# A change to a kernel

A Trainium2 kernel in raw Bass. Each change is traced through the code before it is run; then its result is given, and at the end why.

## The inputs

From the reference program:

~~~python
kernel_name = 'mk_conv_preact_d1_conv_nhwc32_7d4a07'
~~~

The reference program's inputs, by name, type and shape:

~~~text
x: float32 [128, 224, 32, 32]
L0_conv_Wq: float32 [224, 224]
L0_conv_Wk: float32 [224, 224]
L0_conv_Wv: float32 [224, 224]
L0_conv_Wo: float32 [224, 224]
L0_conv_bo: float32 [224]
L0_conv_pos_emb: float32 [1, 1, 8, 16, 16]
L0_conv_scale: float32 [1]
~~~

## The kernel

This version passes the check below. Lines that stand in the diff are not repeated here, as marked.

~~~python
from contextlib import ExitStack
import concourse.bass as bass
from concourse import mybir
from concourse.alu_op_type import AluOpType as ALU
ACT = mybir.ActivationFunctionType
AX = mybir.AxisListType
F32 = mybir.dt.float32
F32R = mybir.dt.float32r
I32 = mybir.dt.int32
F16 = mybir.dt.float16
B, C, HH, WW = 128, 224, 32, 32
WS = 8
NW = HH // WS
TOK = HH * WW
CH, CP = 2, C // 2
HEADS = 8
D = C // HEADS
DP = 32
HG = 2
HPG = HEADS // HG
WIN = NW * NW
PAIRS = 4
TILE = 128
T2 = 2
STEPS = B * TOK // (T2 * TILE)
HALVES = STEPS // 2
HTOK = TOK // 2
G = 16
GROUP_N = C * HH * (WW // G)
EPS = 1e-5
MASK = -1e30
X_SCALE = 16.0
# ... lines 33 to 41 stand in the diff
LOOP_AT = 4
ROUNDS = (STEPS - LOAD_LEAD - LOOP_AT) // PERIOD
LOOP_END = LOOP_AT + ROUNDS * PERIOD
LAST = STEPS + STORE_LAG - 2
def build(nc, x, wq, wk, wv, wo, bo, pos, scale, out):
    ctx = ExitStack()
    with ctx:
        def sb(name, shape, dt=F32):
            return ctx.enter_context(nc.sbuf_tensor(name, shape, dt))
        def sem(name):
            return ctx.enter_context(nc.semaphore(name))
        x_sb = sb("x_sb", [CP, XBUFS, CH, TOK])
        sq = sb("sq", [CP, CH, TOK])
        part = sb("part", [CP, CH, 2 * G])
        st = sb("st", [CP, 2 * G])
        var = sb("var", [CP, G])
        mean_w = sb("mean_w", [CP, WW])
        guess = sb("guess", [CP, G], I32)
        rstd = sb("rstd", [CP, G])
        half_var = sb("half_var", [CP, G])
        three_halves = sb("three_halves", [CP, G])
        newton = sb("newton", [CP, G])
        rstd_t = sb("rstd_t", [CP, TILE])
        xc = sb("xc", [CP, CH, HTOK])
        xn = sb("xn", [CP, CH, HTOK])
        xhi = sb("xhi", [CP, 2, CH, HTOK], F16)
        xlo = sb("xlo", [CP, 2, CH, HTOK], F16)
        q_cut = sb("q_cut", [128, HG, 2, HTOK], F16)
# ... lines 70 to 81 stand in the diff
        wqk_f = sb("wqk_f", [CP, CH, 2 * 256])
        wqk = sb("wqk", [CP, 2, CH, 2 * 256], F16)
        wv_f = sb("wv_f", [CP, CH, C])
        wv_s = sb("wv_s", [CP, 2, CH, C], F16)
        wo_f = sb("wo_f", [128, HG, C])
        wo_s = sb("wo_s", [128, 2, HG, C], F32R)
        bo_sb = sb("bo_sb", [CP, CH])
        scale_sb = sb("scale_sb", [128, 1])
        w_max = sb("w_max", [128, 3])
        w_top = sb("w_top", [128, 3])
        w_pow = sb("w_pow", [128, 3], I32)
        alpha = sb("alpha", [128, 3], I32)
        unscale = sb("unscale", [128, 3])
        s_scale = sb("s_scale", [128, 1])
        pos_f = sb("pos_f", [128, HG, 32])
# ... lines 97 to 116 stand in the diff
        w_scaled = sem("w_scaled")
        w_hi = sem("w_hi")
        w_lo = sem("w_lo")
        summed_x = sem("summed_x")
        squared = sem("squared")
        totals = sem("totals")
        stats = sem("stats")
        refined = sem("refined")
        rstd_ready = sem("rstd_ready")
        centred = sem("centred")
        normed = sem("normed")
        x_hi = sem("x_hi")
        x_lo = sem("x_lo")
# ... lines 130 to 142 stand in the diff
        exped = sem("exped")
# ... lines 144 to 150 stand in the diff
        o_kept = sem("o_kept")
        o_hi = sem("o_hi")
        o_lo = sem("o_lo")
        projected = sem("projected")
        final = sem("final")
        STAT_OPS = 8
        NEWTON = 3
        ROOT_OPS = 4 * NEWTON
        def wait(eng, s, n, i, per_round):
            if isinstance(i, int):
                if n > 0:
                    eng.wait_ge(s, n)
            else:
                assert n > 0
                eng.wait_ge(s, n + i * per_round)
        def rounds(eng, step):
            for t in range(FIRST, LOOP_AT):
                step(t, 0)
            with eng.Fori(0, ROUNDS) as i:
                for t in range(LOOP_AT, LOOP_AT + PERIOD):
                    step(t, i)
            for t in range(LOOP_END, LAST + 1):
                step(t, 0)
        def per_step(eng, s, g, i, each=1):
            wait(eng, s, each * (g + 1), i, each * PERIOD)
        def per_half(eng, s, h, i, each=1):
# ... lines 177 to 182 stand in the diff
        def half_at(t, lead):
            h, r = divmod(t + lead, 2)
            return h if r == 0 and 0 <= h < HALVES else None
        def is_step(g):
# ... lines 187 to 192 stand in the diff
                engine.tensor_tensor(
                    xc[:, ch, :].rearrange("p (r nh w) -> p nh r w", nh=NW, w=WW),
                    x_sb[:, b % XBUFS, ch].rearrange("p (nh r w) -> p nh r w", nh=NW, r=WS)[:, :, hh * 4:hh * 4 + 4, :],
                    mean_w[:, :].unsqueeze(1).unsqueeze(1).broadcast_to((CP, NW, WS // 2, WW)),
                    ALU.subtract).then_inc(centred, 1)
        block = ctx.enter_context(nc.Block())
        @block.sync
        def _(sp):
            sp.wait_ge(zeroed, 8)
            n_w = 0
            def load_weights(dst, src):
                sp.dma_start(dst, src).then_inc(weights_loaded, 16)
            for kind, w in ((0, wq), (1, wk)):
                for ch in range(CH):
                    load_weights(wqk_f[:, ch, kind * 256:kind * 256 + 256].rearrange("p (h d) -> p h d", d=DP)[:, :, 0:D],
                                 w[ch * CP:(ch + 1) * CP, :].rearrange("p (h d) -> p h d", d=D))
                    n_w += 1
            for ch in range(CH):
                load_weights(wv_f[:, ch, :], wv[ch * CP:(ch + 1) * CP, :])
                n_w += 1
            for hg in range(HG):
                for h in range(HPG):
                    row = (hg * HPG + h) * D
                    load_weights(wo_f[h * DP:h * DP + D, hg, :], wo[row:row + D, :])
                    n_w += 1
                for h in range(HPG):
                    for a in range(2):
                        p0 = h * 32 + a * WIN
                        load_weights(pos_f[p0:p0 + WIN, hg, a * WIN:(a + 1) * WIN], pos[0, 0, hg * HPG + h])
                        n_w += 1
            sp.dma_start(bo_sb[:, :], bo.rearrange("(ch p) -> p ch", p=CP),
                         allow_slow_non_contiguous=True).then_inc(weights_loaded, 16)
            load_weights(scale_sb[:, :], scale.partition_broadcast(128))
            assert n_w + 2 == N_WEIGHTS
            def step(t, i):
                b = image_at(t, -STORE_LAG)
                if b is not None:
                    per_step(sp, final, 4 * b + 3, i, CH)
                    sp.dma_start(out[b + i * XBUFS].rearrange("(ch p) y z -> p ch (y z)", p=CP) if isinstance(i, int)
# ... lines 232 to 243 stand in the diff
                    sp.dma_start(x_sb[:, b % XBUFS],
# ... lines 245 to 250 stand in the diff
        @block.tensor
        def _(pe):
            def split_product(dst, w_parts, x_parts, chunks):
                n = 0
                for a, c in PASSES:
                    for ch in range(chunks):
                        last = nc.tensor.matmul(dst, w_parts(a, ch), x_parts(c, ch),
                                                start=(n == 0), stop=(n == 3 * chunks - 1))
                        n += 1
                return last
            x_parts = (xhi, xlo)
            o_parts = (ohi, olo)
            def project_qk(u, j, i):
                h, hg = divmod(u, 2)
# ... lines 265 to 366 stand in the diff
            rounds(pe, step)
# ... lines 368 to 392 stand in the diff
                h = half_at(t, SPLIT_LEAD)
                if h is not None:
                    per_half(act, normed, h, i)
                    per_half(act, qk_done, h - 2, i, 4)
                    per_step(act, v_done, 2 * (h - 2) + 1, i)
                    nc.scalar.activation(xhi[:, h % 2], xn[:, :, :], ACT.Copy).then_inc(x_hi, 1)
                b = image_at(t, SQ_LEAD)
                if b is not None:
                    wait(act, x_loaded[b % XBUFS], 16 * (b // XBUFS + 1), i, 16)
                    per_image(act, summed_x, b - 1, i, 2 * CH)
                    nc.scalar.activation(sq[:, 0, :], x_sb[:, b % XBUFS, 0], ACT.Square).then_inc(squared, 1)
                if is_step(t):
                    per_step(act, shifted, t, i)
                    nc.scalar.activation(sc[:, t % 2], sc[:, t % 2], ACT.Exp).then_inc(exped, 1)
# ... lines 407 to 416 stand in the diff
                if is_step(u):
                    keep_qk(u, 1, i)
                if is_step(t - 1):
# ... lines 420 to 434 stand in the diff
            nc.vector.memset(wqk_f[:, :, :], 0.0).then_inc(zeroed, 1)
            nc.vector.memset(x_scale[:, :], X_SCALE).then_inc(zeroed, 1)
            nc.vector.memset(wo_f[:, :, :], 0.0).then_inc(zeroed, 1)
            nc.vector.memset(pos_f[:, :, :], MASK).then_inc(zeroed, 1)
            nc.vector.memset(ones[:, :], 1.0).then_inc(zeroed, 1)
            nc.vector.memset(three_halves[:, :], 1.5).then_inc(zeroed, 1)
            nc.vector.memset(q_bd[:, :, :, :, :, :].rearrange("p a b c d e -> p (a b c d e)").bitcast(F32), 0.0).then_inc(zeroed, 1)
            nc.vector.memset(w_max[:, :], 0.0).then_inc(zeroed, 1)
            dve.wait_ge(zeroed, 8)
            dve.wait_ge(weights_loaded, 16 * N_WEIGHTS)
            for n, w in enumerate((wqk_f[:, :, 0:256], wqk_f[:, :, 256:512], wv_f[:, :, :])):
                nc.vector.tensor_reduce(w_max[0:CP, n:n + 1], w, AX.XY, ALU.max,
                                        apply_absolute_value=True).then_inc(w_absmax, 1)
            dve.wait_ge(w_allmax, 1)
            n_factor = 0
            def factor(ins):
                nonlocal n_factor
                n_factor += 1
                ins.then_inc(w_factor, 1)
                dve.wait_ge(w_factor, n_factor)
            exponent = 0x7F800000
            factor(nc.vector.tensor_scalar(w_top[:, :], w_top[:, :], 2.0 ** -100, None, ALU.max))
            factor(nc.vector.tensor_scalar(w_pow[:, :], w_top[:, :].bitcast(I32), exponent, None, ALU.bitwise_and))
            factor(nc.vector.tensor_scalar(alpha[:, :], w_pow[:, :], -1.0, float((254 - 1) << 23), ALU.mult, ALU.add))
            factor(nc.vector.tensor_scalar(unscale[:, :], w_pow[:, :].bitcast(F32), 0.125, None, ALU.mult))
            factor(nc.vector.tensor_tensor(s_scale[:, :], unscale[:, 0:1], unscale[:, 1:2], ALU.mult))
            factor(nc.vector.tensor_tensor(s_scale[:, :], s_scale[:, :], scale_sb[:, :], ALU.mult))
            factors = alpha[:, :].bitcast(F32)
            for n, (w, parts) in enumerate(((wqk_f[:, :, 0:256], CP), (wqk_f[:, :, 256:512], CP), (wv_f[:, :, :], CP))):
                nc.vector.tensor_scalar(w, w, factors[0:parts, n:n + 1], None, ALU.mult).then_inc(w_scaled, 1)
            nc.vector.tensor_scalar(wo_f[:, :, :], wo_f[:, :, :], unscale[:, 2:3], None, ALU.mult).then_inc(w_scaled, 1)
            dve.wait_ge(w_hi, 3)
            nc.vector.tensor_copy(pos_sb[:, :, :, :], pos_f[:, :, :].unsqueeze(2).broadcast_to((128, HG, PAIRS, 32))).then_inc(pos_ready, 1)
            dve.wait_ge(pos_ready, 1)
            for parts, full in ((wqk, wqk_f), (wv_s, wv_f), (wo_s, wo_f)):
                nc.vector.tensor_tensor(parts[:, 1], full[:, :, :], parts[:, 0], ALU.subtract).then_inc(w_lo, 1)
            def keep_qk(u, j, i):
                h, hg = divmod(u, 2)
# ... lines 473 to 482 stand in the diff
                make().then_inc(stats, 1)
# ... lines 484 to 490 stand in the diff
                yield lambda: nc.vector.tensor_tensor(var[:, :], var[:, :], msq, ALU.add)
                yield lambda: nc.vector.tensor_scalar(var[:, :], var[:, :], 0.0, EPS, ALU.max, ALU.add)
# ... lines 493 to 508 stand in the diff
                b = g // 4
                if ch == 0:
                    per_step(dve, projected, g, i)
# ... lines 512 to 518 stand in the diff
                if b is None:
                    return
                if ch == 0:
                    wait(dve, x_loaded[b % XBUFS], 16 * (b // XBUFS + 1), i, 16)
                    per_image(dve, totals, b - 1, i)
                nc.vector.tensor_reduce(part[:, ch, 0:G], x_sb[:, b % XBUFS, ch].rearrange(by_group, g=G, w=WW // G),
                                        AX.XY, ALU.add).then_inc(summed_x, 1)
            def group_squares(b, ch, i):
                if b is None:
                    return
                wait(dve, squared, CH * b + ch + 1, i, CH * XBUFS)
# ... lines 530 to 550 stand in the diff
                todo = []
                b_stat = image_at(t, STAT_LEAD)
                if b_stat is not None:
                    per_half(dve, centred, 2 * b_stat - 1, i, CH)
                    per_image(dve, rstd_ready, b_stat - 1, i)
                    todo = list(enumerate(stat_ops(b_stat, i)))
                def small():
                    if todo:
                        if todo[0][0] == 0:
                            per_image(dve, totals, b_stat, i)
                        stat_op(b_stat, i, *todo.pop(0))
                group_sums(image_at(t, RSQ_LEAD), 1, i)
                h = half_at(t, CENTRE_LEAD)
                if h is not None and h % 2 == 0:
                    per_image(dve, stats, h // 2, i, STAT_OPS)
                    per_half(dve, normed, h - 1, i)
                    centre(nc.vector, h, i)
                h = half_at(t, NORM_LEAD)
                if h is not None:
                    per_half(dve, x_hi, h - 1, i)
                    per_half(dve, x_lo, h - 1, i)
                    per_half(dve, centred, h, i, CH)
                    per_image(dve, rstd_ready, h // 2, i)
                    nc.vector.tensor_tensor(
                        xn[:, :, :].rearrange("p ch (r c n) -> p (ch r) c n", c=WS, n=WIN),
                        xc[:, :, :].rearrange("p ch (r n c) -> p (ch r) c n", c=WS, n=WIN),
                        rstd_t[:, :].rearrange("p (c n) -> p c n", n=WIN).unsqueeze(1).broadcast_to((CP, CH * WS // 2, WS, WIN)),
                        ALU.mult).then_inc(normed, 1)
                small()
                if is_step(t):
                    per_step(dve, exped, t, i)
                    nc.vector.reduce_sum(sm[:, t % 2], rows, axis=AX.X).then_inc(row_sum, 1)
                small()
                if is_step(t):
                    per_step(dve, row_sum, t, i)
                    nc.vector.reciprocal(rs[:, t % 2], sm[:, t % 2]).then_inc(inverted, 1)
                small()
# ... lines 588 to 605 stand in the diff
                n = 0
                y = guess[:, :].bitcast(F32)
                for k in range(NEWTON):
                    for make in (lambda: nc.gpsimd.tensor_tensor(newton[:, :], y, y, ALU.mult),
                                 lambda: nc.gpsimd.tensor_tensor(newton[:, :], newton[:, :], half_var[:, :], ALU.mult),
                                 lambda: nc.gpsimd.tensor_tensor(newton[:, :], three_halves[:, :], newton[:, :], ALU.subtract),
                                 lambda: nc.gpsimd.tensor_tensor(rstd[:, :], y, newton[:, :], ALU.mult)):
                        wait(pool, refined, ROOT_OPS * b + n, i, ROOT_OPS * XBUFS)
                        make().then_inc(refined, 1)
                        n += 1
                    y = rstd[:, :]
                per_image(pool, refined, b, i, ROOT_OPS)
                c2 = WS // 2
                by_token = (CP, c2, 2 * NW, NW)
                nc.gpsimd.tensor_tensor(
                    rstd_t[:, :].rearrange("p (c x nw) -> p c x nw", c=c2, nw=NW),
                    rstd[:, :].rearrange("p (nw c) -> p c nw", c=c2).unsqueeze(2).broadcast_to(by_token),
                    x_scale[:, :].unsqueeze(1).unsqueeze(1).broadcast_to(by_token), ALU.mult).then_inc(rstd_ready, 1)
# ... lines 624 to 631 stand in the diff
                by_row = (128, UNIT, 32)
                if is_step(t):
                    per_step(pool, maxed, t, i)
                    nc.gpsimd.tensor_tensor(rows, rows, mx[:, t % 2].unsqueeze(2).broadcast_to(by_row),
                                            ALU.subtract).then_inc(shifted, 1)
                g = t - OUT_LAG
                if is_step(g):
                    per_step(pool, o_hi, g, i)
                    nc.gpsimd.tensor_tensor(olo[:, g % 2], in_x_order(o_f[:, g % 2]), ohi[:, g % 2],
                                            ALU.subtract).then_inc(o_lo, 1)
                split = half_at(t, SPLIT_LEAD) is not None
                if not split:
                    rest_of_values(t + PROJ_LEAD, i)
                if is_step(t):
                    per_step(pool, inverted, t, i)
                    nc.gpsimd.tensor_tensor(rows, rows, rs[:, t % 2].unsqueeze(2).broadcast_to(by_row),
                                            ALU.mult).then_inc(probs, 1)
                b = image_at(t, STAT_LEAD)
                if b is not None:
                    root(b, i)
                b = image_at(t, NORM_LEAD)
                if b is not None:
                    per_image(pool, stats, b, i, STAT_OPS)
                    per_half(pool, normed, 2 * b, i)
                    centre(nc.gpsimd, 2 * b + 1, i)
                h = half_at(t, SPLIT_LEAD)
                if h is not None:
                    per_half(pool, x_hi, h, i)
                    nc.gpsimd.tensor_tensor(xlo[:, h % 2], xn[:, :, :], xhi[:, h % 2],
                                            ALU.subtract).then_inc(x_lo, 1)
                if split:
                    rest_of_values(t + PROJ_LEAD, i)
            pool.wait_ge(zeroed, 8)
            pool.wait_ge(w_absmax, 3)
            nc.gpsimd.partition_all_reduce(w_top[:, :], w_max[:, :], 128, bass.bass_isa.ReduceOp.max).then_inc(w_allmax, 1)
            rounds(pool, step)
N_WEIGHTS = 2 * CH + CH + HG * (HPG + 2 * HPG) + 2
_INS = ["x", "L0_conv_Wq", "L0_conv_Wk", "L0_conv_Wv", "L0_conv_Wo", "L0_conv_bo", "L0_conv_pos_emb", "L0_conv_scale"]
def kernel(**inputs):
    import numpy as np
    import concourse.bacc as bacc
    from concourse.bass_utils import run_bass_kernel_spmd
    nc = bacc.Bacc("TRN2", target_bir_lowering=False, num_devices=1)
    arrays, args = {}, []
    for name in _INS:
        a = np.ascontiguousarray(inputs[name])
        arrays[f"in_{name}"] = a
        args.append(nc.dram_tensor(f"in_{name}", a.shape, F32, kind="ExternalInput").ap())
    out = nc.dram_tensor("out_y", (B, C, HH, WW), F32, kind="ExternalOutput").ap()
    build(nc, *args, out)
    r = run_bass_kernel_spmd(nc, [arrays], core_ids=[0])
    return r.results[0]["out_y"]
~~~

## The check

Each version is built for the chip and then run in the instruction-level simulator with its race detector on. The run must end, and the outputs must be finite and agree with the reference within bounds. A version can fail by a data race, a semaphore race, a deadlock, NaN or inf, wrong values, a read of memory that it has not written, or a refusal by the build. The simulator fills memory that was never written with NaN and refuses most reads of bytes that still belong to an earlier tile.

## Change 1, to the kernel above

~~~diff
--- before.py
+++ after.py
@@ -33,9 +33,9 @@
 PASSES = ((0, 0), (0, 1), (1, 0))
 UNIT = T2 * HG * PAIRS
 XBUFS = 4
-VBUFS = 8
+VT = 2 * T2 * HG
 LOAD_LEAD, RSUM_LEAD, SQ_LEAD, RSQ_LEAD, STAT_LEAD = 10, 9, 9, 8, 7
-CENTRE_LEAD, NORM_LEAD, SPLIT_LEAD, PROJ_LEAD = 6, 5, 4, 3
+CENTRE_LEAD, NORM_LEAD, SPLIT_LEAD, PROJ_LEAD, PLACE_LEAD = 6, 5, 4, 3, 1
 OUT_LAG, FINAL_LAG, STORE_LAG = 2, 3, 6
 PERIOD = 4 * XBUFS
 FIRST = -LOAD_LEAD
@@ -70,12 +70,14 @@
         q_bd = sb("q_bd", [128, 2, HG, 2, HPG, HTOK], F16)
         k_sb = sb("k_sb", [128, 2, HG, 2, HTOK], F16)
         v_f = sb("v_f", [128, T2 * C])
-        v_sb = sb("v_sb", [128, VBUFS, 2, T2 * HG * 128], F16)
+        v_cut = sb("v_cut", [128, 2, 2, HPG * D, VT], F16)
+        v_bd = sb("v_bd", [128, 2, 2, PAIRS, 128, VT], F16)
         sc = sb("sc", [128, 2, UNIT * 32])
         mx = sb("mx", [128, 2, UNIT])
         sm = sb("sm", [128, 2, UNIT])
         rs = sb("rs", [128, 2, UNIT])
-        pt = sb("pt", [128, 2, 2, T2 * HG * 128], F16)
+        pt_f = sb("pt_f", [128, UNIT * 32])
+        pt = sb("pt", [128, 2, 2, UNIT * 32], F16)
         o_f = sb("o_f", [128, 2, T2 * HG, TILE])
         ohi = sb("ohi", [128, 2, T2 * HG, WIN, WS], F32R)
         olo = sb("olo", [128, 2, T2 * HG, WIN, WS], F32R)
@@ -97,20 +99,20 @@
         pos_sb = sb("pos_sb", [128, HG, PAIRS, 32])
         ones = sb("ones", [CP, CP])
         x_scale = sb("x_scale", [CP, 1])
-        ident = sb("ident", [128, 128])
-        ps_qk = ctx.enter_context(nc.psum_tensor("ps_qk", [128, 512], F32))
-        ps_vo = ctx.enter_context(nc.psum_tensor("ps_vo", [128, 512], F32))
-        ps_s = ctx.enter_context(nc.psum_tensor("ps_s", [128, 512], F32))
-        ps_t = ctx.enter_context(nc.psum_tensor("ps_t", [128, 512], F32))
-        ps_pv = ctx.enter_context(nc.psum_tensor("ps_pv", [128, PAIRS, 512], F32))
+        ps_q = ctx.enter_context(nc.psum_tensor("ps_q", [128, HTOK], F32))
+        ps_k = ctx.enter_context(nc.psum_tensor("ps_k", [128, HTOK], F32))
+        ps_qk = (ps_q, ps_k)
+        ps_v = ctx.enter_context(nc.psum_tensor("ps_v", [128, T2, 256], F32))
+        ps_out = ctx.enter_context(nc.psum_tensor("ps_out", [128, 512], F32))
+        ps_s = [ctx.enter_context(nc.psum_tensor(f"ps_s{n}", [128, UNIT * 32], F32)) for n in range(2)]
+        ps_o = ctx.enter_context(nc.psum_tensor("ps_o", [128, UNIT * 32], F32))
+        ps_tot = ctx.enter_context(nc.psum_tensor("ps_tot", [128, 2 * G], F32))
         x_loaded = [sem(f"x_loaded{s}") for s in range(XBUFS)]
         y_stored = [sem(f"y_stored{s}") for s in range(XBUFS)]
         weights_loaded = sem("weights_loaded")
         zeroed = sem("zeroed")
         pos_ready = sem("pos_ready")
-        ident_zero = sem("ident_zero")
         v_zeroed = sem("v_zeroed")
-        ident_ready = sem("ident_ready")
         w_absmax = sem("w_absmax")
         w_allmax = sem("w_allmax")
         w_factor = sem("w_factor")
@@ -130,13 +132,13 @@
         qk_done = sem("qk_done")
         qk_hi = sem("qk_hi")
         qk_kept = sem("qk_kept")
-        q_placed = [sem(f"q_placed{hg}") for hg in range(HG)]
+        q_placed = sem("q_placed")
+        v_placed = [sem(f"v_placed{n}") for n in range(2)]
         v_done = sem("v_done")
         v_out = sem("v_out")
         v_hi = sem("v_hi")
         v_kept = sem("v_kept")
         scored = sem("scored")
-        part_added = sem("part_added")
         biased = sem("biased")
         maxed = sem("maxed")
         shifted = sem("shifted")
@@ -144,7 +146,7 @@
         row_sum = sem("row_sum")
         inverted = sem("inverted")
         probs = sem("probs")
-        transposed = sem("transposed")
+        turned = sem("turned")
         pt_hi = sem("pt_hi")
         pt_kept = sem("pt_kept")
         pv_done = sem("pv_done")
@@ -177,6 +179,9 @@
             wait(eng, s, each * (h + 1), i, each * PERIOD // 2)
         def per_image(eng, s, b, i, each=1):
             wait(eng, s, each * (b + 1), i, each * PERIOD // 4)
+        def values_placed(eng, h, i):
+            each = 16 * HPG * PAIRS
+            wait(eng, v_placed[h % 2], each * (h // 2 + 1), i, each * PERIOD // 4)
         def image_at(t, lead):
             b, r = divmod(t + lead, 4)
             return b if r == 0 and 0 <= b < B else None
@@ -187,6 +192,9 @@
             return 0 <= g < STEPS
         def in_x_order(ap):
             return ap.rearrange("p u (c n) -> p u n c", c=WS)
+        def cut_values(u, part):
+            n = (u % 2) * T2 * HG
+            return v_cut[:, (u // 2) % 2, part, :, n:n + T2 * HG].rearrange("p x (t g) -> p t g x", g=HG)
         def centre(engine, h, i):
             b, hh = divmod(h, 2)
             for ch in range(CH):
@@ -232,12 +240,12 @@
                                  else out[bass.ds(b + i * XBUFS, 1)].rearrange("o (ch p) y z -> p (o ch) (y z)", p=CP),
                                  x_sb[:, b % XBUFS]).then_inc(y_stored[b % XBUFS], 16)
                 u = t + PROJ_LEAD
-                if is_step(u):
-                    h, hg = divmod(u, 2)
+                if is_step(u) and u % 2 == 1:
+                    h = u // 2
                     wait(sp, qk_kept, 2 * u + 1, i, 2 * PERIOD)
                     for hd in range(HPG):
                         p = slice(hd * DP, hd * DP + DP)
-                        sp.dma_start(q_bd[p, h % 2, hg, :, hd, :], q_cut[p, hg]).then_inc(q_placed[hg], 16)
+                        sp.dma_start(q_bd[p, h % 2, :, :, hd, :], q_cut[p]).then_inc(q_placed, 16)
                 b = image_at(t, LOAD_LEAD)
                 if b is not None:
                     wait(sp, y_stored[b % XBUFS], 16 * (b // XBUFS), i, 16)
@@ -245,6 +253,14 @@
                                  x[b + i * XBUFS].rearrange("(ch p) y z -> p ch (y z)", p=CP) if isinstance(i, int)
                                  else x[bass.ds(b + i * XBUFS, 1)].rearrange("o (ch p) y z -> p (o ch) (y z)", p=CP)
                                  ).then_inc(x_loaded[b % XBUFS], 16)
+                g = t + PLACE_LEAD
+                if is_step(g):
+                    h, hh = divmod(g, 2)
+                    per_step(sp, v_kept, 2 * h + 1, i)
+                    for pr in (2 * hh, 2 * hh + 1):
+                        for hd in range(HPG):
+                            sp.dma_start(v_bd[hd * 32:hd * 32 + 32, h % 2, :, pr, hd * DP:hd * DP + D, :],
+                                         v_cut[pr * 32:pr * 32 + 32, h % 2, :, hd * D:hd * D + D, :]).then_inc(v_placed[h % 2], 16)
             rounds(sp, step)
             for s in range(XBUFS):
                 sp.wait_ge(y_stored[s], 16 * (B // XBUFS))
@@ -265,102 +281,85 @@
                 if hg == 0 and j == 0:
                     per_half(pe, x_hi, h, i)
                     per_half(pe, x_lo, h, i)
-                n = 2 * u + j
-                wait(pe, qk_kept, n, i, 2 * PERIOD)
+                wait(pe, qk_kept, 2 * (u - 1) + j + 1, i, 2 * PERIOD)
                 c0 = (j * HG + hg) * 128
-                split_product(ps_qk[:, :], lambda a, ch: wqk[:, a, ch, c0:c0 + 128],
+                split_product(ps_qk[j][:, :], lambda a, ch: wqk[:, a, ch, c0:c0 + 128],
                               lambda c, ch: x_parts[c][:, h % 2, ch, :], CH).then_inc(qk_done, 1)
             def project_v(g, i):
                 h = g // 2
-                if is_step(g - PROJ_LEAD - FINAL_LAG):
-                    per_step(pe, final, g - PROJ_LEAD - FINAL_LAG, i, CH)
-                else:
-                    per_step(pe, v_hi, g - 1, i)
+                per_step(pe, v_hi, g - 1, i)
                 for t2 in range(T2):
                     tok = (g % 2) * 256 + t2 * TILE
-                    last = split_product(ps_vo[:, t2 * 256:t2 * 256 + C],
+                    last = split_product(ps_v[:, t2, 0:C],
                                          lambda a, ch: x_parts[a][:, h % 2, ch, tok:tok + TILE],
                                          lambda c, ch: wv_s[:, c, ch, :], CH)
                 last.then_inc(v_done, 1)
-            def score(g, t2, i):
-                for hg in range(HG):
-                    for pr in range(PAIRS):
-                        pair = ((g % 2) * T2 + t2) * PAIRS + pr
-                        col = (hg * PAIRS + pr) * 64
-                        q_hi, q_lo = (q_bd[:, (g // 2) % 2, hg, a].rearrange("p h (c r) -> p (h c) r", r=HTOK // 32)[:, :, pair]
-                                      for a in range(2))
-                        keys = k_sb[:, (g // 2) % 2, hg, :, pair * 32:pair * 32 + 32]
-                        nc.tensor.matmul(ps_s[:, col:col + 64].rearrange("p (a c) -> p a c", a=2), q_hi, keys,
-                                         start=True, stop=False)
-                        last = nc.tensor.matmul(ps_s[:, col:col + 32], q_lo, keys[:, 0], start=False, stop=True)
-                last.then_inc(scored, 1)
-            def weigh_values(g, t2):
-                for un in (t2 * HG, t2 * HG + 1):
-                    cols = slice(un * 128, un * 128 + 128)
-                    for n, (a, c) in enumerate(PASSES):
+            def score(g):
+                for t2 in range(T2):
+                    for hg in range(HG):
                         for pr in range(PAIRS):
-                            p = slice(pr * 32, pr * 32 + 32)
-                            last = nc.tensor.matmul(ps_pv[:, pr, cols], v_sb[p, g % VBUFS, a, cols], pt[p, g % 2, c, cols],
-                                                    start=(n == 0), stop=(n == 2))
+                            pair = ((g % 2) * T2 + t2) * PAIRS + pr
+                            col = ((t2 * HG + hg) * PAIRS + pr) * 32
+                            for n, (a, c) in enumerate(PASSES):
+                                last = nc.tensor.matmul(
+                                    ps_s[g % 2][:, col:col + 32],
+                                    q_bd[:, (g // 2) % 2, hg, a].rearrange("p h (c r) -> p (h c) r", r=HTOK // 32)[:, :, pair],
+                                    k_sb[:, (g // 2) % 2, hg, c, pair * 32:pair * 32 + 32],
+                                    start=(n == 0), stop=(n == 2))
+                return last
+            def weigh_values(g):
+                for t2 in range(T2):
+                    for hg in range(HG):
+                        for pr in range(PAIRS):
+                            col = ((t2 * HG + hg) * PAIRS + pr) * 32
+                            for n, (a, c) in enumerate(PASSES):
+                                last = nc.tensor.matmul(
+                                    ps_o[:, col:col + 32],
+                                    v_bd[:, (g // 2) % 2, a, pr, :, ((g % 2) * T2 + t2) * HG + hg],
+                                    pt[:, g % 2, c, col:col + 32],
+                                    start=(n == 0), stop=(n == 2))
                 return last
             def step(t, i):
-                if is_step(t - 1):
-                    g = t - 1
-                    per_step(pe, probs, g, i)
-                    per_step(pe, pt_kept, g - 1, i)
-                    for u in range(T2 * HG):
-                        last = nc.tensor.transpose(ps_t[:, u * 128:(u + 1) * 128],
-                                                   sc[:, g % 2, u * 128:(u + 1) * 128], ident[:, :])
-                    last.then_inc(transposed, 1)
-                if is_step(t):
-                    wait(pe, biased, T2 * t + 1, i, T2 * PERIOD)
-                    score(t, 1, i)
                 u = t + PROJ_LEAD
                 if is_step(u):
                     project_qk(u, 0, i)
                     project_v(u, i)
                 if is_step(t - 1):
-                    per_step(pe, pt_kept, t - 1, i)
-                    per_step(pe, v_kept, t - 1, i)
-                    per_step(pe, o_kept, t - 2, i)
-                    weigh_values(t - 1, 0)
+                    g = t - 1
+                    per_step(pe, pt_kept, g, i)
+                    if g % 2 == 0:
+                        values_placed(pe, g // 2, i)
+                    per_step(pe, o_kept, g - 1, i)
+                    per_step(pe, o_hi, g - 1, i)
+                    weigh_values(g).then_inc(pv_done, 1)
                 b = image_at(t, STAT_LEAD)
                 if b is not None:
                     per_image(pe, summed_x, b, i, 2 * CH)
-                    per_step(pe, biased, t, i, T2)
+                    wait(pe, stats, STAT_OPS * (b - 1) + 1, i, STAT_OPS * XBUFS)
                     for ch in range(CH):
-                        last = nc.tensor.matmul(ps_s[0:CP, 0:2 * G], ones[:, :], part[:, ch],
+                        last = nc.tensor.matmul(ps_tot[0:CP, :], ones[:, :], part[:, ch],
                                                 start=(ch == 0), stop=(ch == CH - 1))
                     last.then_inc(totals, 1)
                 if is_step(u):
                     project_qk(u, 1, i)
-                if is_step(t - 1):
-                    weigh_values(t - 1, 1).then_inc(pv_done, 1)
                 g = t + 1
                 if is_step(g):
                     if g % 2 == 0:
-                        per_half(pe, q_placed[0], g // 2, i, 16 * HPG)
-                        per_half(pe, q_placed[1], g // 2, i, 16 * HPG)
+                        per_half(pe, q_placed, g // 2, i, 16 * HPG)
                         per_half(pe, qk_kept, g // 2, i, 4)
-                    per_step(pe, biased, t, i, T2)
-                    b = image_at(t, STAT_LEAD)
-                    if b is not None:
-                        wait(pe, stats, STAT_OPS * b + 1, i, STAT_OPS * XBUFS)
-                    score(g, 0, i)
+                    per_step(pe, biased, g - 2, i)
+                    score(g).then_inc(scored, 1)
                 g = t - OUT_LAG
                 if is_step(g):
                     per_step(pe, o_hi, g, i)
                     per_step(pe, o_lo, g, i)
-                    last_v = min(t + PROJ_LEAD, STEPS - 1)
-                    per_step(pe, v_hi, last_v, i)
-                    if not is_step(u):
-                        per_step(pe, final, g - 1, i, CH)
+                    per_step(pe, final, g - 1, i, CH)
                     for ch in range(CH):
-                        last = split_product(ps_vo[0:CP, ch * 256:ch * 256 + 256],
+                        last = split_product(ps_out[0:CP, ch * 256:ch * 256 + 256],
                                              lambda a, hg: wo_s[:, a, hg, ch * CP:(ch + 1) * CP],
                                              lambda c, hg: o_parts[c][:, g % 2, hg::HG].rearrange("p t (nh nw) c -> p nh t (nw c)", nh=NW), HG)
                     last.then_inc(projected, 1)
-            pe.wait_ge(ident_ready, 1)
+            pe.wait_ge(v_zeroed, 1)
             pe.wait_ge(zeroed, 8)
             pe.wait_ge(w_hi, 3)
             pe.wait_ge(w_lo, 3)
@@ -368,25 +367,19 @@
         @block.scalar
         def _(act):
             act.wait_ge(w_scaled, 4)
-            act.wait_ge(v_zeroed, 1)
             for hi, full in ((wqk, wqk_f), (wv_s, wv_f), (wo_s, wo_f)):
                 nc.scalar.activation(hi[:, 0], full[:, :, :], ACT.Copy).then_inc(w_hi, 1)
             def keep_qk(u, j, i):
                 h, hg = divmod(u, 2)
                 wait(act, qk_done, 2 * u + j + 1, i, 2 * PERIOD)
                 if j == 0:
-                    per_half(act, q_placed[hg], h - 1, i, 16 * HPG)
+                    per_half(act, q_placed, h - 1, i, 16 * HPG)
                     nc.scalar.activation(q_cut[:, hg, 0].rearrange("p (c r) -> p r c", c=32),
-                                         ps_qk[:, :].rearrange("p (r c) -> p r c", c=32), ACT.Copy).then_inc(qk_hi, 1)
+                                         ps_q[:, :].rearrange("p (r c) -> p r c", c=32), ACT.Copy).then_inc(qk_hi, 1)
                 else:
-                    per_step(act, scored, 2 * (h - 2) + 1, i, T2)
-                    nc.scalar.activation(k_sb[:, h % 2, hg, 0], ps_qk[:, :], ACT.Copy).then_inc(qk_hi, 1)
+                    per_step(act, scored, 2 * (h - 2) + 1, i)
+                    nc.scalar.activation(k_sb[:, h % 2, hg, 0], ps_k[:, :], ACT.Copy).then_inc(qk_hi, 1)
             def step(t, i):
-                if is_step(t - 1):
-                    g = t - 1
-                    per_step(act, transposed, g, i)
-                    per_step(act, pv_done, g - 2, i)
-                    nc.scalar.activation(pt[:, g % 2, 0], ps_t[:, :], ACT.Copy).then_inc(pt_hi, 1)
                 u = t + PROJ_LEAD
                 if is_step(u):
                     keep_qk(u, 0, i)
@@ -407,10 +400,10 @@
                 if is_step(u):
                     per_step(act, v_done, u, i)
                     per_step(act, v_kept, u - 1, i)
-                    values = ps_vo[:, :].rearrange("p (t c) -> p t c", t=T2)[:, :, 0:C]
-                    nc.scalar.activation(v_f[:, :].rearrange("p (t c) -> p t c", t=T2), values, ACT.Copy).then_inc(v_out, 1)
-                    nc.scalar.activation(v_sb[:, u % VBUFS, 0].rearrange("p (t h d) -> p t h d", t=T2, d=DP)[:, :, :, 0:D],
-                                         values.rearrange("p t (h d) -> p t h d", d=D), ACT.Copy).then_inc(v_hi, 1)
+                    h = u // 2
+                    values_placed(act, h - 2, i)
+                    nc.scalar.activation(v_f[:, :].rearrange("p (t c) -> p t c", t=T2), ps_v[:, :, 0:C], ACT.Copy).then_inc(v_out, 1)
+                    nc.scalar.activation(cut_values(u, 0), ps_v[:, :, 0:C].rearrange("p t (g x) -> p t g x", g=HG), ACT.Copy).then_inc(v_hi, 1)
                 b = image_at(t, SQ_LEAD)
                 if b is not None:
                     nc.scalar.activation(sq[:, 1, :], x_sb[:, b % XBUFS, 1], ACT.Square).then_inc(squared, 1)
@@ -420,15 +413,12 @@
                     g = t - 1
                     per_step(act, pv_done, g, i)
                     per_step(act, projected, g - 2, i)
-                    for hd in range(HPG):
-                        p = slice(hd * DP, hd * DP + DP)
-                        last = nc.scalar.activation(
-                            o_f[p, g % 2].rearrange("p u (pr i) -> p u pr i", i=32),
-                            ps_pv[p, :, :].rearrange("p pr (u h i) -> p u pr h i", u=T2 * HG, h=HPG)[:, :, :, hd, :],
-                            ACT.Copy)
-                    last.then_inc(o_kept, 1)
-                    per_step(act, o_kept, g, i)
-                    nc.scalar.activation(ohi[:, g % 2], in_x_order(o_f[:, g % 2]), ACT.Copy).then_inc(o_hi, 1)
+                    nc.scalar.activation(o_f[:, g % 2], ps_o[:, :].rearrange("p (u n) -> p u n", u=T2 * HG), ACT.Copy).then_inc(o_kept, 1)
+                    nc.scalar.activation(ohi[:, g % 2], in_x_order(ps_o[:, :].rearrange("p (u n) -> p u n", u=T2 * HG)), ACT.Copy).then_inc(o_hi, 1)
+                if is_step(t):
+                    per_step(act, turned, t, i)
+                    per_step(act, pv_done, t - 2, i)
+                    nc.scalar.activation(pt[:, t % 2, 0], pt_f[:, :], ACT.Copy).then_inc(pt_hi, 1)
             rounds(act, step)
         @block.vector
         def _(dve):
@@ -473,10 +463,10 @@
                 wait(dve, qk_hi, 2 * u + j + 1, i, 2 * PERIOD)
                 if j == 0:
                     out_, hi_ = (q_cut[:, hg, a].rearrange("p (c r) -> p r c", c=32) for a in (1, 0))
-                    nc.vector.tensor_tensor(out_, ps_qk[:, :].rearrange("p (r c) -> p r c", c=32), hi_,
+                    nc.vector.tensor_tensor(out_, ps_q[:, :].rearrange("p (r c) -> p r c", c=32), hi_,
                                             ALU.subtract).then_inc(qk_kept, 1)
                 else:
-                    nc.vector.tensor_tensor(k_sb[:, h % 2, hg, 1], ps_qk[:, :], k_sb[:, h % 2, hg, 0],
+                    nc.vector.tensor_tensor(k_sb[:, h % 2, hg, 1], ps_k[:, :], k_sb[:, h % 2, hg, 0],
                                             ALU.subtract).then_inc(qk_kept, 1)
             def stat_op(b, i, n, make):
                 wait(dve, stats, STAT_OPS * b + n, i, STAT_OPS * XBUFS)
@@ -484,7 +474,7 @@
             def stat_ops(b, i):
                 mean, msq = st[:, 0:G], st[:, G:2 * G]
                 two = (CP, G, WW // G)
-                yield lambda: nc.vector.tensor_scalar(st[:, :], ps_s[0:CP, 0:2 * G], 1.0 / GROUP_N, None, ALU.mult)
+                yield lambda: nc.vector.tensor_scalar(st[:, :], ps_tot[0:CP, :], 1.0 / GROUP_N, None, ALU.mult)
                 yield lambda: nc.vector.tensor_copy(mean_w[:, :].rearrange("p (g w) -> p g w", g=G),
                                                     mean.unsqueeze(2).broadcast_to(two))
                 yield lambda: nc.vector.scalar_tensor_tensor(var[:, :], mean, -1.0, mean, ALU.mult, ALU.mult)
@@ -493,16 +483,6 @@
                 yield lambda: nc.vector.tensor_scalar(half_var[:, :], var[:, :], 0.5, None, ALU.mult)
                 yield lambda: nc.vector.tensor_scalar(guess[:, :], var[:, :].bitcast(I32), 1, None, ALU.logical_shift_right)
                 yield lambda: nc.vector.tensor_scalar(guess[:, :], guess[:, :], -1.0, float(0x5F3759DF), ALU.mult, ALU.add)
-            def add_bias(t, t2, a, i):
-                if not is_step(t):
-                    return
-                n = T2 * t + t2 + 1
-                wait(dve, scored if a == 0 else part_added, n, i, T2 * PERIOD)
-                tile = sc[:, t % 2, t2 * 256:t2 * 256 + 256].rearrange("p (u c) -> p u c", c=32)
-                other = tile if a else pos_sb[:, :, :, :].rearrange("p hg pr c -> p (hg pr) c")
-                nc.vector.scalar_tensor_tensor(
-                    tile, ps_s[:, :].rearrange("p (u a c) -> p u a c", a=2, c=32)[:, :, a, :], s_scale[:, :], other,
-                    ALU.mult, ALU.add).then_inc(biased if a else part_added, 1)
             def add_out(g, ch, i):
                 if not is_step(g):
                     return
@@ -512,7 +492,7 @@
                 r0 = (g % 4) * T2
                 xr = x_sb[:, b % XBUFS, ch].rearrange("p (nh y) -> p nh y", nh=NW)[:, :, r0 * WW:(r0 + T2) * WW]
                 nc.vector.scalar_tensor_tensor(
-                    xr, ps_vo[0:CP, ch * 256:ch * 256 + 256].rearrange("p (nh y) -> p nh y", nh=NW),
+                    xr, ps_out[0:CP, ch * 256:ch * 256 + 256].rearrange("p (nh y) -> p nh y", nh=NW),
                     bo_sb[:, ch:ch + 1], xr, ALU.add, ALU.add).then_inc(final, 1)
             by_group = "p (y g w) -> p g y w"
             def group_sums(b, ch, i):
@@ -530,21 +510,20 @@
                 nc.vector.tensor_reduce(part[:, ch, G:2 * G], sq[:, ch].rearrange(by_group, g=G, w=WW // G),
                                         AX.XY, ALU.add).then_inc(summed_x, 1)
             def step(t, i):
-                add_bias(t, 0, 0, i)
-                add_bias(t, 0, 1, i)
+                rows = sc[:, t % 2].rearrange("p (u c) -> p u c", c=32)
+                if is_step(t):
+                    per_step(dve, scored, t, i)
+                    per_step(dve, turned, t - 2, i)
+                    nc.vector.scalar_tensor_tensor(
+                        sc[:, t % 2].rearrange("p (t2 c) -> p t2 c", t2=T2),
+                        ps_s[t % 2][:, :].rearrange("p (t2 c) -> p t2 c", t2=T2), s_scale[:, :],
+                        pos_sb[:, :, :, :].rearrange("p hg pr c -> p (hg pr c)").unsqueeze(1).broadcast_to((128, T2, HG * PAIRS * 32)),
+                        ALU.mult, ALU.add).then_inc(biased, 1)
+                    per_step(dve, biased, t, i)
+                    nc.vector.reduce_max(mx[:, t % 2], rows, axis=AX.X).then_inc(maxed, 1)
                 add_out(t - FINAL_LAG, 0, i)
                 add_out(t - FINAL_LAG, 1, i)
                 group_squares(image_at(t, STAT_LEAD), 1, i)
-                add_bias(t, 1, 0, i)
-                g = t - 1
-                if is_step(g):
-                    per_step(dve, pt_hi, g, i)
-                    nc.vector.tensor_tensor(pt[:, g % 2, 1], ps_t[:, :], pt[:, g % 2, 0], ALU.subtract).then_inc(pt_kept, 1)
-                add_bias(t, 1, 1, i)
-                rows = sc[:, t % 2].rearrange("p (u c) -> p u c", c=32)
-                if is_step(t):
-                    per_step(dve, biased, t, i, T2)
-                    nc.vector.reduce_max(mx[:, t % 2], rows, axis=AX.X).then_inc(maxed, 1)
                 u = t + PROJ_LEAD
                 if is_step(u):
                     keep_qk(u, 0, i)
@@ -588,18 +567,22 @@
                 group_sums(image_at(t, RSUM_LEAD), 0, i)
                 group_squares(image_at(t, RSQ_LEAD), 0, i)
                 small()
+                if is_step(t):
+                    per_step(dve, probs, t, i)
+                    per_step(dve, pt_kept, t - 1, i)
+                    nc.vector.transpose(pt_f[:, :], sc[:, t % 2]).then_inc(turned, 1)
+                small()
                 if is_step(u):
                     keep_qk(u, 1, i)
+                if is_step(t):
+                    per_step(dve, pt_hi, t, i)
+                    nc.vector.tensor_tensor(pt[:, t % 2, 1], pt_f[:, :], pt[:, t % 2, 0], ALU.subtract).then_inc(pt_kept, 1)
                 while todo:
                     small()
             rounds(dve, step)
         @block.gpsimd
         def _(pool):
-            nc.gpsimd.memset(ident[:, :], 0.0).then_inc(ident_zero, 1)
-            nc.gpsimd.memset(v_sb[:, :, :, :].rearrange("p a b c -> p (a b c)").bitcast(F32), 0.0).then_inc(v_zeroed, 1)
-            pool.wait_ge(ident_zero, 1)
-            nc.gpsimd.affine_select(out=ident[:, :], in_=ident[:, :], compare_op=ALU.not_equal, fill=1.0,
-                                    base=0, pattern=[[-1, 128]], channel_multiplier=1).then_inc(ident_ready, 1)
+            nc.gpsimd.memset(v_bd[:].rearrange("p a b c d e -> p (a b c d e)").bitcast(F32), 0.0).then_inc(v_zeroed, 1)
             def root(b, i):
                 per_image(pool, stats, b, i, STAT_OPS)
                 per_half(pool, normed, 2 * b - 1, i)
@@ -624,8 +607,9 @@
             def rest_of_values(u, i):
                 if is_step(u):
                     per_step(pool, v_hi, u, i)
-                    rest, lead = (v_sb[:, u % VBUFS, a].rearrange("p (h d) -> p h d", d=DP)[:, :, 0:D] for a in (1, 0))
-                    nc.gpsimd.tensor_tensor(rest, v_f[:, :].rearrange("p (h d) -> p h d", d=D), lead,
+                    if u % 2 == 1:
+                        per_step(pool, pv_done, u - 4, i)
+                    nc.gpsimd.tensor_tensor(cut_values(u, 1), v_f[:, :].rearrange("p (t g x) -> p t g x", t=T2, g=HG), cut_values(u, 0),
                                             ALU.subtract).then_inc(v_kept, 1)
             def step(t, i):
                 rows = sc[:, t % 2].rearrange("p (u c) -> p u c", c=32)
~~~

### Trace

1. Hunks in order.
 - Constants: `VBUFS` gives way to `VT = 8` and `PLACE_LEAD = 1`.
 - SBUF: `v_sb` becomes `v_cut` and `v_bd`; `pt_f` is new; `ident` goes.
 - PSUM: `ps_q`, `ps_k`, `ps_v`, `ps_out`, `ps_s[2]`, `ps_o`, `ps_tot`.
 - Semaphores: one `q_placed`, two `v_placed`, `turned`; `part_added`, `transposed`, `ident_*` go.
 - Helpers `values_placed`, `cut_values`.
 - SP: query placement once per half, value placement by 16 DMAs per half.
 - PE: new guards, three-pass scores, block-diagonal values, no transpose.
 - ACT: copies into `v_cut`, two reads of `ps_o`, `pt` high part.
 - DVE: one bias op, `transpose`, `pt` low part. Pool: memset of `v_bd`, low part of `v_cut`.

2. Space. PSUM: seven full 2 KiB banks (`ps_v` is 2*256*4 = 2048 B) plus `ps_tot` of 128 B in the eighth. SBUF: x_sb 32768, q_bd 32768, v_bd 2*2*4*128*8*2 = 32768, v_cut 7168, sq, k_sb 8192 each; all named tensors come to about 188 KB, against about 212,800 B usable. It fits with room.

3. Score layout. Stationary `q_bd[...][:, :, pair]` is 128 rows (head, d) by 128 columns (head, query); moving keys are 32 columns. Column `((t2 * HG + hg) * PAIRS + pr) * 32` reaches 480+32 = 512. The bias AP is [128, 2, 256], and `pos_sb` flattened is 256 per t2, so (hg, pr, c) agrees. Each three-pass group ends before the next start clears the bank's bits, so no partial sum is lost.

4. Does a DVE transpose give the right matrix? The Trainium skill's VectorE page says it transposes 32×32 blocks independently. `sc` holds (head, query) by (unit, key), so each block stays put and becomes (head, key) by (unit, query). That is the moving operand needed against `v_bd` rows (head, key). The block limit is exactly what the algorithm wants.

5. Value layout. `cut_values(u, part)` is [128, 2, 2, 112], matching `ps_v` seen as `p t g x`. Column n = (u%2)*4 + t2*2 + hg, the same as `((g % 2) * T2 + t2) * HG + hg`. The DMAs copy [32, 2, 28, 8] from partitions pr*32 to partitions hd*32, columns hd*32..+28. Steps hh = 0 and 1 cover pr 0,1 and 2,3. Unwritten rows and columns come from the memset: 16384 fp16 seen as 8192 fp32. All 112*8 elements of `v_cut` are written before `v_kept` reaches 2h+2.

6. Is the memset ordered before the DMAs? PE waits `v_zeroed` before its rounds; v_done leads to v_hi, v_kept, then SP. Closed.

7. Reuse of `v_bd`. Half h overwrites the buffer last read at step 2(h-2)+1 = 2h-3. Pool at u = 2h+1 waits `pv_done` for u-4 = 2h-3, then increments v_kept; SP waits for step 2h+1. First reuse, h = 2: u = 5, pv_done >= 2, steps 0 and 1 done. Closed.

8. Reuse of `v_cut` and counts of `v_placed`. ACT at half h waits `values_placed(h-2)`. h = 0 and 1 give n = 0; h = 2 gives 256 on semaphore 0, which is 16 DMAs of 16. In the loop a round adds 256*4, for four halves of each parity. Batch h+2 cannot be issued until h is complete, so the full count has one meaning. The last count is 128*256 = 32768; no printed line or page gives a limit that it breaks, so this remains a small doubt.

9. `q_placed`. At u = 2h+1, SP waits qk_kept 2u+1 = 4h+3, so both hg of `q_cut` are cut. That count includes (2h, 1), for which ACT waited `scored` of step 2(h-2)+1; hence old `q_bd` reads are finished. ACT waits 64*h before overwriting `q_cut`. Round stride 64*8 = 512 is eight halves. Closed.

10. PSUM banks. ps_q/ps_k: `2 * (u - 1) + j + 1` is exactly the previous keep of that bank. ps_v: v_hi(g-1) follows both ACT reads. ps_s: biased(g-2). ps_o: both o_kept and o_hi of g-1. ps_out: final(g-1). ps_tot: first stat op of b-1. Each bank's second engine is shut out, which covers the collision rule of the skill's PSUM page.

11. Can Pool read `o_f` on `o_hi` alone, since ACT no longer waits `o_kept`? The skill's PSUM page gives ACT's queue as strict FIFO, which by itself concerns issue order. The second ACT op reads `ps_o`, not `o_f`, so ACT needs no wait itself. Pool's `per_step(pool, o_hi, g, i)` has the same shape as v_f: v_out, then v_hi, and Pool waits only v_hi, accepted by the checked version's detector. PE's next `weigh_values` waits on both separately. This leaves a small residue rather than a found race.

12. `sc`, `pt_f`, `pt`. DVE bias t waits turned(t-2); transpose waits probs(t) and pt_kept(t-1), which implies ACT's read of `pt_f`. ACT writes pt[t%2] after pv_done(t-2), DVE's low part after pt_hi(t). Closed.

13. Deadlock for a middle step t. PE t-1 scores t; DVE biases and takes the maximum; Pool shifts; ACT exponentiates; DVE sums and inverts; Pool makes probs; DVE transposes; ACT ends with pt_hi; DVE ends with pt_kept. PE t runs weigh(t-1) before project_qk(u,1), on which ACT's keep depends. On odd t Pool takes v_hi(u) before probs; ACT's v_hi needs only exp, v_done, v_kept(u-1) and an old placement. On even t Pool's pv_done(t-1) comes from PE step t, which needs DVE t-1. SP step t for g = t+1 needs v_kept from Pool step t-1 or t-2. No cycle.

14. Edges. Step t = 508: `split` is false, u = 511, pv_done(507) is at PE step 508 and independent of Pool's step 508. Loop t = 4: all waits have n > 0 (values_placed 256, turned 3, projected 2, stats 17 at t = 5). `LOOP_END` is 500, and every added stride fits 16 steps.

15. Weighing: no fault was reached. The riskiest new access is the DMA overwrite of `v_bd[h % 2]` under PE reads, closed by `per_step(pool, pv_done, u - 4, i)` before `v_kept`. The forecast is a pass, with residual doubt over the semaphore maximum and the relaxed `o_f` ordering.

Verdict before the run: it passes the check (chance of passing: 83 in 100).

### Result

The version passed the check.

## Why change 1 passed

A near version failed with a semaphore race:

~~~text
SemaphoreRace: Activation (I-5492) waits for semaphore $132 v_placed >= 256, which can be met by SP (I-108) (incremented it to 144), SP (I-109) (incremented it to 160), SP (I-110) (incremented it to 176), SP (I-111) (incremented it to 192), SP (I-112) (incremented it to 208), SP (I-113) (incremented it to 224), SP (I-114) (incremented it to 240), SP (I-115) (incremented it to 256) and also by SP (I-110) (incremented it to 176), SP (I-111) (incremented it to 192), SP (I-112) (incremented it to 208), SP (I-113) (incremented it to 224), SP (I-114) (incremented it to 240), SP (I-115) (incremented it to 256), SP (I-117) (incremented it to 272), SP (I-118) (incremented it to 288): on hardware the  [cut]
~~~

From that version to this one:

~~~diff
--- before.py
+++ after.py
@@ -134,5 +134,5 @@
         qk_kept = sem("qk_kept")
         q_placed = sem("q_placed")
-        v_placed = sem("v_placed")
+        v_placed = [sem(f"v_placed{n}") for n in range(2)]
         v_done = sem("v_done")
         v_out = sem("v_out")
@@ -180,4 +180,7 @@
         def per_image(eng, s, b, i, each=1):
             wait(eng, s, each * (b + 1), i, each * PERIOD // 4)
+        def values_placed(eng, h, i):
+            each = 16 * HPG * PAIRS
+            wait(eng, v_placed[h % 2], each * (h // 2 + 1), i, each * PERIOD // 4)
         def image_at(t, lead):
             b, r = divmod(t + lead, 4)
@@ -258,5 +261,5 @@
                         for hd in range(HPG):
                             sp.dma_start(v_bd[hd * 32:hd * 32 + 32, h % 2, :, pr, hd * DP:hd * DP + D, :],
-                                         v_cut[pr * 32:pr * 32 + 32, h % 2, :, hd * D:hd * D + D, :]).then_inc(v_placed, 16)
+                                         v_cut[pr * 32:pr * 32 + 32, h % 2, :, hd * D:hd * D + D, :]).then_inc(v_placed[h % 2], 16)
             rounds(sp, step)
             for s in range(XBUFS):
@@ -326,5 +329,5 @@
                     per_step(pe, pt_kept, g, i)
                     if g % 2 == 0:
-                        per_half(pe, v_placed, g // 2, i, 16 * HPG * PAIRS)
+                        values_placed(pe, g // 2, i)
                     per_step(pe, o_kept, g - 1, i)
                     per_step(pe, o_hi, g - 1, i)
@@ -399,5 +402,5 @@
                     per_step(act, v_kept, u - 1, i)
                     h = u // 2
-                    per_half(act, v_placed, h - 2, i, 16 * HPG * PAIRS)
+                    values_placed(act, h - 2, i)
                     nc.scalar.activation(v_f[:, :].rearrange("p (t c) -> p t c", t=T2), ps_v[:, :, 0:C], ACT.Copy).then_inc(v_out, 1)
                     nc.scalar.activation(cut_values(u, 0), ps_v[:, :, 0:C].rearrange("p t (g x) -> p t g x", g=HG), ACT.Copy).then_inc(v_hi, 1)
~~~

The change could most easily have broken at the completion count of the value DMAs. Each half issues 16 DMAs of 16, so 256. SP starts half 1 once `per_step(sp, v_kept, 2 * h + 1, i)` is met, with no wait for half 0's DMAs.

In the near version both halves incremented one `v_placed`. ACT's wait for 256, guarding reuse of half 0's `v_cut`, could then be met with half 0 unfinished. The message lists one set ending at I-115 (256) and another including I-117 and I-118 (288). Those two are likely half 1's DMAs.

Here `.then_inc(v_placed[h % 2], 16)` and `values_placed` split the count by parity. The next user of a semaphore is half h+2. Its DMAs need `v_kept`, hence `v_hi`, and ACT issues that copy only after `values_placed(act, h - 2, i)`. So 256*(h//2+1) has one meaning. The loop stride, 256*16//4 = 1024, equals four halves of 256.

The rule comes from the message, and the Trainium skill's DMA page agrees: two DMAs in flight sharing a semaphore can fill each other's count, with stale data observed on trn2. The near version on a chip: not run.

The trace in hindsight. The forecast was right. Step 8 decided it: batch h+2 cannot be issued until h is complete, which is what the two semaphores give and the single one lacked. Step 15 ranked the `v_bd` overwrite as riskiest, while the near version broke at the count of step 8; step 7's guard on that overwrite holds too.

Recounted and matching: 16384 fp16 in `v_bd`, `LOOP_END` 500, 17 for `stats` at t = 5, 128*256 = 32768.

The pass settles, for this build and simulator only, step 8's doubt about 32768 and step 11's about `o_f` read after `o_hi`. Step 11 leaned partly on the same pattern with `v_f` in the checked version. The chip is not run.

To carry over. When a change places data by several DMAs per buffer half, check whether the next half's increments are ordered after this half's increments or after the wait for this half's full count. If they are ordered after neither, a shared semaphore is ambiguous, and a parity split holds only if the increments that reuse each semaphore are ordered after its previous increments or after the wait that counts them.
